# A change to a kernel

A Trainium2 kernel in raw Bass. Each change is traced through the code before it is run; then its result is given, and at the end why.

## The inputs

From the reference program:

~~~python
kernel_name = 'mk_lm_tower_d1_tok_ids256_r4_e03eda'
~~~

The reference program's inputs, by name, type and shape:

~~~text
x: int32 [4, 512]
mask_BSS_b0_1: bool [4, 512, 512]
fside_BSS_rel_dist: float32 [4, 512, 512]
L0_tok_atom_embed: float32 [100, 64]
L0_tok_neighbor_embed: float32 [100, 64]
L0_tok_w_rd: float32 [64]
L0_tok_w1: float32 [128, 64]
L0_tok_b1: float32 [64]
L0_tok_gamma: float32 [64]
L0_tok_beta: float32 [64]
L0_tok_w2: float32 [64, 64]
L0_tok_b2: float32 [64]
L0_attn_pos_phases: float32 [4096, 32]
L0_attn_window_deltas: float32 [5]
L0_attn_mc_w: float32 [64, 64]
L0_attn_mc_b: float32 [64]
L0_attn_hop_w1: float32 [96, 64]
L0_attn_hop_b1: float32 [64]
L0_attn_hop_w2: float32 [64, 132]
L0_attn_hop_b2: float32 [132]
L0_attn_cpe_w: float32 [64, 32]
L0_attn_cpe_b: float32 [32]
L0_attn_ve_w: float32 [64, 64]
L0_attn_ve_b: float32 [64]
L0_attn_kce_w: float32 [64, 64]
L0_attn_kce_b: float32 [64]
L0_attn_ksk_w1: float32 [128, 64]
L0_attn_ksk_b1: float32 [64]
L0_attn_ksk_w2: float32 [64, 32]
L0_attn_ksk_b2: float32 [32]
L0_attn_sg_w1: float32 [64, 32]
L0_attn_sg_b1: float32 [32]
L0_attn_sg_w2: float32 [32, 1]
L0_attn_sg_b2: float32 [1]
L0_attn_ln_g: float32 [64]
L0_attn_ln_b: float32 [64]
L0_attn_out_w: float32 [64, 64]
L0_attn_out_b: float32 [64]
L0_ffn_Wg: float32 [64, 8]
L0_ffn_bg: float32 [8]
L0_ffn_W1: float32 [8, 64, 128]
L0_ffn_b1: float32 [8, 128]
L0_ffn_W2: float32 [8, 128, 64]
L0_ffn_b2: float32 [8, 64]
~~~

## The kernel

This version passes the check below. Parts that the changes do not touch are left out, as marked.

~~~python
from contextlib import ExitStack
import numpy as np
import concourse.bass as bass
from concourse import mybir
F32 = mybir.dt.float32
F32R = mybir.dt.float32r
BF16 = mybir.dt.bfloat16
U8 = mybir.dt.uint8
I8 = mybir.dt.int8
I32 = mybir.dt.int32
ALU = mybir.AluOpType
ACT = mybir.ActivationFunctionType
AX_X = mybir.AxisListType.X
P = 128
B, L, D = 4, 512, 64
NG, NH_ = 2, 2
NC = L // P
ATOMS = 100
PH, H, W = 32, 4, 5
# ... lines 20 to 24 left out
TWO_PI = 6.283185
# ... lines 26 to 32 left out
EARLY = [("atom_T1", D + 1, ATOMS), ("neigh_T", D, ATOMS), ("w1a_b1", D + 1, D), ("w1b", D, D),
         ("w_rd", D, 1), ("part_id", P, 1), ("gamma", P, 1), ("beta", P, 1), ("w2_bd", P, P),
         ("b2_rows", P, D), ("ident", P, P), ("tri", P, P), ("half_ones", P, NH_)]
FOLD = [("pp_tok", P, NC * PH), ("deltas", P, W), ("kce_T_bd", P, P), ("ksk1c_bd", P, P), ("ksk1c_dup", D, P),
        ("kce_b", D, 1), ("ksk_b1", P, 1), ("vk_bd", P, VK), ("vk_b", P, VK), ("ln_g", P, 1), ("out_bd", P, P),
        ("ln_b", D, P), ("out_w", D, D), ("out_b", P, D)]
# ... lines 39 to 44 left out
ORDER = ("T0 T0 T0 T1 T0 T1 T0 T0 T1 T0 T1 P0 P0 T1 P0 T1 Q0 P0 T1 W0 P0 Q0 P1 Q0 Q0 P1 Q0 Q0 Q0 Q0 P1 C0 P1 "
         "P1 C0 Q1 C0 Q1 C0 C0 Q1 C0 C0 Q1 C0 C0 X0 Q1 X0 Q1 X0 C1 Q1 X0 X0 Q1 C1 X0 C1 X0 C1 X0 C1 X0 C1 X0 "
         "C1 X0 C1 X0 C1 X0 X0 X1 X0 X0 X1 X0 X0 X0 X1 X0 X0 X0 X1 X0 X0 X1 X1 X1 X1 X1 X0 X1 X1 X1 X1 X1 X1 "
         "X1 X1 X1 X1 X1 X1 X1 X1 X1 X1").split()
# ... lines 49 to 60 left out
def tower(nc, ids, dist, mask, early, folded, late, ffn, mrows, out):
# ... lines 62 to 65 left out
    with ExitStack() as ctx:
        def sb(name, shape, dt=F32):
            return ctx.enter_context(nc.sbuf_tensor(name, shape, dt))
        def sem(name):
            return ctx.enter_context(nc.semaphore(name))
        bank = [ctx.enter_context(nc.psum_tensor(f"bank{i}", [P, 512], F32)) for i in range(8)]
        early_sb = sb("early_sb", [P, early_n])
        late_sb = sb("late_sb", [P, late_n])
        ffn_sb = sb("ffn_sb", [P, ffn_n])
        fold_sb = sb("fold_sb", [P, fold_n])
        def view(tile, table):
            return {k: tile[0:r, a:b] for k, (r, a, b) in table.items()}
        K = view(early_sb, early_at) | view(late_sb, late_at) | view(ffn_sb, ffn_at) | view(fold_sb, fold_at)
        ones = sb("ones", [P, 512])
        invpos = sb("invpos", [P, L])
# ... lines 81 to 86 stand in the diff
        ksk_bias = sb("ksk_bias", [P, 1])
        outw_g = sb("outw_g", [P, P])
        row_bias = sb("row_bias", [P, D])
        NA = NC * PH + W
        ang = sb("ang", [P, NA])
        ang_n = sb("ang_n", [P, NA])
        ang_abs = sb("ang_abs", [P, NA])
# ... lines 94 to 101 left out
        onehot = sb("onehot", [ATOMS, B * L])
        neigh = sb("neigh", [P, B, NC, D])
        dist_sb = sb("dist_sb", [P, B, NC, L])
        mask_in = sb("mask_in", [P, B, NC, L // 4], I32)
        mask_sb = mask_in[:, :, :, :].bitcast(U8)
        sq = sb("sq", [P, 8, D + 1])
        sq_c = sb("sq_c", [P, L])
# ... lines 109 to 115 stand in the diff
        rs_u = sb("rs_u", [P, 40])
        rs_q = sb("rs_q", [P, 40])
        rs_w = sb("rs_w", [P, 40])
        st_c = sb("st_c", [P, 8])
        rs_y = sb("rs_y", [P, 40])
        proj = sb("proj", [P, 5, L])
        x_t, cx, hop_g, ksk_g, sg_g = [proj[0:n, i] for i, n in enumerate((P, P, P, P, 2 * SGH))]
        vk = sb("vk", [P, NG, NC, VK])
        vk_flat = vk[:, 1].rearrange("p c k -> p (c k)")
        f_t, hn = vk_flat[:, 0:L], vk_flat[:, L:2 * L].rearrange("p (c f d) -> p c f d", f=NH_, d=D)
        kph = sb("kph", [P, NG, 2, 8, PH])
        kph_abs = sb("kph_abs", [P, 2, 8, PH])
        zg = sb("zg", [P, NG, 40])
        tg = sb("tg", [P, NG, 40])
        gate = sb("gate", [P, NG, 8])
        gsum = sb("gsum", [P, NG, 8])
# ... lines 132 to 136 left out
        gcr = sb("gcr", [P, NG, 8])
# ... lines 138 to 146 left out
        feat = sb("feat", [P, NG, 2, 8, P])
        dist_flat = dist_sb[:, :, :, :].rearrange("p b c l -> p (b c l)")
        q_t = dist_flat[:, 0:1024].rearrange("p (c f i) -> p c f i", f=NH_, i=P)
        k_t = dist_flat[:, 1024:2048].rearrange("p (c f i) -> p c f i", f=NH_, i=P)
        s_m = dist_flat[:, 2048:3072].rearrange("p (a k f i) -> p a k f i", a=2, k=2, i=P)
        state = dist_flat[:, 3072:3072 + 3 * P].rearrange("p (c d) -> p c d", d=P)
        comb = dist_flat[:, 3584:4096].rearrange("p (c f d) -> p c f d", f=NH_, d=D)
        cc_t = dist_flat[:, 4608:5120]
        t_c = dist_flat[:, 5120:7168].rearrange("p (g t q) -> p g t q", g=NG, t=8)
        th = dist_flat[:, 7168:8192].rearrange("p (t q) -> p t q", t=8)
        h3 = sb("h3", [P, NG, NC, NH_, D])
        xhl = sb("xhl", [P, 8, D + P], F32R)
        x2 = hc
        x2_t = sb("x2_t", [P, L])
        xp1 = [sb(f"xp1_{g}", [P, 8 * P], F32R) for g in range(NG)]
        xp2 = [sb(f"xp2_{g}", [P, 8 * P], F32R) for g in range(NG)]
# ... lines 163 to 165 left out
        best = sb("best", [P, 8])
        mask_flat = mask_in[:, :, :, :].rearrange("p b c l -> p (b c l)").bitcast(F32)
        rest_in = mask_flat[:, 0:1024]
        picked = slice(MASK_AT, MASK_AT + MASK_ROWS)
        hid = sb("hid", [P, HB, 512])
        y_t = proj[:, 3:5]
        early_in, ids_in, fold_in, late_in, ffn_in = [sem(n + "_in") for n in ("early", "ids", "fold", "late", "ffn")]
# ... lines 173 to 188 stand in the diff
        turn_bank = (6, 4)
        block = ctx.enter_context(nc.Block())
        def v8(t):
            return t.rearrange("p c f d -> p (c f) d")
        def bc(t, n):
            return t.unsqueeze(2).broadcast_to([P, t.shape[1], n])
        def bc_rows(t, n):
            return t.unsqueeze(2).broadcast_to([t.shape[0], t.shape[1], n])
        def rows_bc(t, n):
            return t.unsqueeze(1).broadcast_to([P, n, t.shape[1]])
        def b3(i):
            return bank[i][:, :].rearrange("p (t d) -> p t d", d=D)
        def pair(t, c):
            return t[:, c, :, :].rearrange("p f d -> p (f d)")
# ... lines 203 to 207 left out
        def _(sp):
# ... lines 209 to 220 left out
            sp.wait_ge(S["dist_masked"], 2 * B)
            sp.dma_start(rest_in, mrows).then_inc(ffn_in, 16)
            for g in range(NG):
                for k in range(2):
                    sp.wait_ge(S["y_set"], 2 * g + k + 1)
                    for f in range(NH_):
# ... lines 227 to 230 left out
        def _(pool):
            nc.gpsimd.iota(invpos[:, :], [[1, L]], base=1, channel_multiplier=0,
                           allow_small_or_imprecise_dtypes=True).then_inc(S["pos_set"], 1)
            nc.gpsimd.memset(ones[:, :], 1.0).then_inc(S["ones_set"], 1)
            nc.gpsimd.memset(half_pi[:, :], PI / 2).then_inc(S["ones_set"], 1)
            nc.gpsimd.memset(sq[:, :, D:D + 1], EPS).then_inc(S["ones_set"], 1)
            one = xhl[:, :, 2 * D:2 * D + MASK_ROWS].bitcast(F32)
            nc.gpsimd.memset(one[:, :, 0:1], 1.0).then_inc(S["ones_set"], 1)
            nc.gpsimd.memset(one[:, :, 1:], 0.0).then_inc(S["ones_set"], 1)
            flags = xhl[:, :, 2 * D + MASK_ROWS:].bitcast(F32)
            nc.gpsimd.memset(flags[:, :, 2 * E:2 * E + 1], 1.0).then_inc(S["ones_set"], 1)
            nc.gpsimd.memset(flags[:, :, 2 * E + 1:], 0.0).then_inc(S["ones_set"], 1)
            def token(g):
                for f in range(NH_):
                    b = 2 * g + f
                    pool.wait_ge(dist_in[b], 32)
                    for c in range(NC):
                        diag = mask_sb[:, b, c, c * P:(c + 1) * P].bitcast(I8)
                        nc.gpsimd.affine_select(out=diag, in_=diag, compare_op=ALU.not_equal, fill=0.0, base=0,
                                                pattern=[[-1, P]], channel_multiplier=1).then_inc(S["diag_off"], 1)
# ... lines 251 to 255 left out
                if g == 0:
                    pool.wait_ge(S["trig_set"], 2)
                    for n in range(NG):
                        for f in range(NH_):
                            for k, trig in ((0, ang_cos), (1, ang_sin)):
                                dst = feat[:, n, 1, :, k * PH:(k + 1) * PH].rearrange("p (c f) q -> p c f q", f=2)[:, :, f]
                                nc.gpsimd.tensor_copy(dst, trig[:, 0:NC * PH].rearrange("p (c q) -> p c q", q=PH)
                                                      ).then_inc(S["kang_set"], 1)
                yield
            def project(g):
                yield
                pool.wait_ge(S["fused_set"], 1)
                pool.wait_ge(S["x_set"], g + 1)
                pool.wait_ge(S["xt_mm"], g + 1)
                nc.gpsimd.tensor_tensor(v8(x[:, g]), v8(h[:, g]), v8(x[:, g]), ALU.add).then_inc(pool_step, 1)
                pool.wait_ge(pool_step, g + 1)
                nc.gpsimd.tensor_tensor(v8(x[:, g]), v8(x[:, g]), rows_bc(row_bias[:, :], 8),
                                        ALU.add).then_inc(S["hx_set"], 1)
# ... lines 274 to 290 left out
        def _(act):
            def token(g):
                if g:
                    yield
                act.wait_ge(S["neigh_mm"], g + 1)
                nc.scalar.copy(neigh[:, 2 * g:2 * g + 2].rearrange("p b c d -> p (b c) d"),
                               b3(5 if g == 0 else 7)).then_inc(S["neigh_set"], 1)
# ... lines 298 to 300 left out
                act.wait_ge(S["h1_mm"], g + 1)
                if g:
                    act.wait_ge(S["h1t_mm"], g)
                nc.scalar.copy(h1_t[:, :], bank[4][:, :]).then_inc(S["h1_copied"], 1)
                yield
                act.wait_ge(S["h1t_mm"], g + 1)
                if g:
                    act.wait_ge(S["x_set"], g)
                nc.scalar.activation(sq[:, :, 0:D], b3(6), ACT.Square, scale=D ** -0.5).then_inc(S["h1_sq"], 1)
                yield
                act.wait_ge(S["hn_mm"], g + 1)
                if g:
                    act.wait_ge(S["h2_mm"], g)
# ... lines 314 to 321 stand in the diff
                    act.wait_ge(S["trig_abs"], 1)
                    nc.scalar.activation(ang_sin[:, :], ang[:, :], ACT.Sin).then_inc(S["trig_set"], 1)
                    nc.scalar.activation(ang_cos[:, :], ang_abs[:, :], ACT.Sin, bias=half_pi[:, :],
                                         scale=-1.0).then_inc(S["trig_set"], 1)
                yield
            def project(g):
# ... lines 328 to 349 left out
                nc.scalar.activation(tg[:, g], zg[:, g], ACT.Tanh, scale=0.5).then_inc(S["tg_set"], 1)
# ... lines 351 to 362 left out
            def queries(g):
# ... lines 364 to 368 left out
                for k in range(2):
                    for n, src, bias, scale in ((3, kph[:, g, k], None, TWO_PI / 2), (2, kph_abs[:, k], half_pi, -TWO_PI / 2)):
                        ins = nc.scalar.activation(feat[:, g, k, :, n * PH:(n + 1) * PH], src, ACT.Sin, scale=scale,
# ... lines 372 to 377 left out
                for k in range(2):
# ... lines 379 to 381 left out
                    nc.scalar.activation(q_sc[:, 1, 4 * k:4 * k + 4], th[:, 4 * k:4 * k + 4], ACT.Sin,
                                         scale=TWO_PI / 2).then_inc(S["sin_set"], 1)
                    act.wait_ge(S["tha_set"], 2 * g + k + 1)
                    nc.scalar.activation(q_sc[:, 0, 4 * k:4 * k + 4], thn[:, 4 * k:4 * k + 4], ACT.Sin,
                                         bias=half_pi[:, :], scale=-TWO_PI / 2).then_inc(S["cos_set"], 1)
# ... lines 387 to 389 left out
            def chunks(g):
# ... lines 391 to 400 left out
                                   bank[6 + k][:, :]).then_inc(S["qtr_set"], 1)
                yield
                yield
                yield
                yield
                yield
# ... lines 407 to 413 stand in the diff
                yield
                yield
            def weights(g):
                act.wait_ge(ffn_in, 32)
                nc.scalar.copy(eb2[picked, 0:D], K["e_b2"][picked, :]).then_inc(S["b2_hi"], 1)
                nc.scalar.copy(w1lo[:, :], rest_in).then_inc(S["w1_hi"], 1)
# ... lines 420 to 427 stand in the diff
                yield
                for k in range(2):
                    act.wait_ge(S["xp1_mm"], 2 * g + k + 1)
                    nc.scalar.copy(xp1[g][:, 512 * k:512 * k + 512], bank[x_bank[g] + k][:, :]).then_inc(S["xp1_set"], 1)
                yield
                yield
                for k in range(2):
                    act.wait_ge(S["xp2_mm"], 2 * g + k + 1)
                    nc.scalar.copy(xp2[g][:, 512 * k:512 * k + 512], bank[x_bank[g] + k][:, :]).then_inc(S["xp2_set"], 1)
                yield
                def copy_y(k):
                    act.wait_ge(S["y_mm"], 8 * g + 4 * k + 4)
                    if g:
                        act.wait_ge(S["yt_mm"], k + 1)
                    nc.scalar.copy(y_t[:, k], bank[2][:, :]).then_inc(S["y_copied"], 1)
                for n in range(19):
                    if n == 10:
                        copy_y(0)
                    if n < 16:
                        at = 16 * g + n
                        act.wait_ge(S["hid_mm"], at + 1)
                        if at >= HB:
                            act.wait_ge(S["y_mm"], (at - HB) // 2 + 1)
                        nc.scalar.activation(hid[:, at % HB], bank[hid_bank[at % 3]][:, :], ACT.Gelu).then_inc(S["hid_set"], 1)
# ... lines 452 to 456 left out
        def _(pe):
            ident = K["ident"]
# ... lines 459 to 464 left out
            def token(g):
                if g == 0:
                    pe.wait_ge(S["ids_set"], 2)
                    for n in range(B):
                        nc.tensor.matmul(bank[n][0:ATOMS, :], pick_bf[:, n * ATOMS:(n + 1) * ATOMS], ids_bf[:, :],
                                         start=True, stop=True).then_inc(S["spread_mm"], 1)
                    pe.wait_ge(S["w1_centred"], 2)
                    nc.tensor.matmul(bank[6][0:ATOMS, 0:D], K["atom_T1"], w1ac[:, :], start=True, stop=True)
                    nc.tensor.matmul(bank[6][0:ATOMS, D:2 * D], K["neigh_T"], w1bc[:, :], start=True,
                                     stop=True).then_inc(S["tables_mm"], 1)
                    pe.wait_ge(S["tables_set"], 1)
                    pe.wait_ge(S["onehot_set"], 4)
                if g:
                    yield
                for t in range(8):
                    at = (8 * g + t) * P
                    mm = nc.tensor.matmul(b3(5 if g == 0 else 7)[:, t], onehot[:, at:at + P], tables[:, D:2 * D],
                                          start=True, stop=True)
                mm.then_inc(S["neigh_mm"], 1)
                if g == 0:
                    yield
                if g:
                    pe.wait_ge(S["h1_copied"], g)
                def rows(f):
                    return bank[4][f * D:(f + 1) * D, :]
                for f in range(NH_):
# ... lines 491 to 494 left out
                pe.wait_ge(S["neigh_set"], g + 1)
                for j in range(NC):
                    for f in range(NH_):
                        b = 2 * g + f
                        if j % 2 == 0:
                            pe.wait_ge(S["dist_masked"], 2 * b + j // 2 + 1)
                        mm = nc.tensor.matmul(rows(f), neigh[:, b, j], dist_sb[:, b, j], start=False,
                                              stop=(j == NC - 1), skip_group_check=True)
                mm.then_inc(S["h1_mm"], 1)
                if g == 0:
                    fold()
                yield
                pe.wait_ge(S["h1_copied"], g + 1)
                if g:
                    pe.wait_ge(S["h1_norm"], g)
                for c in range(NC):
                    mm = nc.tensor.transpose(bank[6][:, c * P:(c + 1) * P], h1_t[:, c * P:(c + 1) * P], ident)
# ... lines 512 to 529 stand in the diff
                pe.wait_ge(late_in, 16)
                pe.wait_ge(S["x_set"], g + 1)
                if g:
                    pe.wait_ge(S["gate_read"], g)
                for c in range(NC):
                    mm = nc.tensor.transpose(bank[0][:, c * P:(c + 1) * P], pair(x[:, g], c), ident)
                mm.then_inc(S["xt_mm"], 1)
# ... lines 537 to 596 left out
            def chunks(g):
                pe.wait_ge(S["k_feat"], 2 * g + 2)
                pe.wait_ge(S["kang_set"], 8)
                if g == 0:
                    pe.wait_ge(S["h_set"], NG)
                pe.wait_ge(S["h3_set"], g) if g else pe.wait_ge(S["h1_copied"], NG)
                if g:
                    pe.wait_ge(S["var_read"], g)
                for k in range(2):
                    for t in range(4):
                        mm = nc.tensor.transpose(bank[4 + k][:, t * P:(t + 1) * P], feat[:, g, 1, 4 * k + t], ident)
                    mm.then_inc(S["ktr_mm"], 1)
                yield
                pe.wait_ge(S["q_sum"], 2 * g + 2)
# ... lines 611 to 621 stand in the diff
                    mm.then_inc(S["qtr_mm"], 1)
                yield
                def scores(c):
                    at = g * NC + c
                    pe.wait_ge(S["qtr_set"], 2 * g + c // 2 + 1)
                    pe.wait_ge(S["ktr_set"], 2 * g + 2)
                    if c:
# ... lines 629 to 634 left out
                    for f in range(NH_):
                        mm = nc.tensor.matmul(bank[5][:, f * P:(f + 1) * P], k_t[hi, c, f], q_t[hi, c, f], start=True, stop=True)
                    mm.then_inc(S["s_mm"], 1)
                def chunk_state(c):
# ... lines 639 to 642 left out
                    for f in range(NH_):
# ... lines 644 to 648 left out
                def outputs(c):
# ... lines 650 to 654 left out
                    for f in range(NH_):
                        nc.tensor.matmul(out_rows(c, f), vk[:, g, c, f * D:(f + 1) * D], s_m[:, c % 2, 0, f],
                                         start=True, stop=False, skip_group_check=True)
                    for f in range(NH_):
                        mm = nc.tensor.matmul(out_rows(c, f), values(g)[:, c, f], s_m[:, c % 2, 1, f],
                                              start=False, stop=(c == 0), skip_group_check=True)
                    if c:
                        for f in range(NH_):
# ... lines 663 to 671 left out
                    outputs(c)
                    if c < NC - 1:
                        yield
                yield
                pe.wait_ge(S["comb_sq"], g + 1)
                for c in range(NC):
                    mm = nc.tensor.matmul(bank[4][:, c * NH_:(c + 1) * NH_], sq_c[:, c * P:(c + 1) * P], K["half_ones"],
# ... lines 679 to 703 stand in the diff
                    mm = nc.tensor.matmul(bank[i + 3][:, c * 2 * E:(c + 1) * 2 * E], x2_t[:, c * P:(c + 1) * P], K["wg_bd"],
                                          start=True, stop=True)
                mm.then_inc(S["score_mm"], 1)
                yield
                pe.wait_ge(S["xhl_set"], g + 1)
                f32 = xhl[:].bitcast(F32)
                for n in range(2):
                    for t in range(4):
                        mm = nc.tensor.transpose(bank[i + n][:, t * P:(t + 1) * P], f32[:, 4 * n + t, 0:2 * D], ident)
                    mm.then_inc(S["xp1_mm"], 1)
                yield
                yield
                pe.wait_ge(S["mask_set"], g + 1)
                for n in range(2):
                    pe.wait_ge(S["xp1_set"], 2 * g + n + 1)
                    for t in range(4):
                        mm = nc.tensor.transpose(bank[i + n][:, t * P:(t + 1) * P], f32[:, 4 * n + t, D:D + P], ident)
                    mm.then_inc(S["xp2_mm"], 1)
                yield
                pe.wait_ge(S["w1_hi"], 2)
                pe.wait_ge(S["w1_lo"], 1)
                if g == 0:
                    pe.wait_ge(S["score_read"], 1)
                def hidden(n):
                    k, e = n // E, n % E
                    if n == 0:
                        pe.wait_ge(S["xp2_set"], 2 * g + 1)
                    if n == E or (n == 1 and g == 0):
                        pe.wait_ge(S["xp2_set"], 2 * g + 2)
                    if n >= 3 or g:
                        pe.wait_ge(S["hid_set"], 16 * g + n - 2)
# ... lines 735 to 737 left out
                    nc.tensor.matmul(o, w1lo[:, e * HID:(e + 1) * HID], xp2[g][:, toks], start=False,
                                     stop=True).then_inc(S["hid_mm"], 1)
                def back(n):
                    k, e = n // E, n % E
                    at = 16 * g + n
                    if e == 0:
                        if g or k:
                            pe.wait_ge(S["y_copied"], 2 * g + k)
                        pe.wait_ge(S["b2_lo"], 1)
                        nc.tensor.matmul(bank[2][:, :], eb2[picked, :], xp2[g][picked, k * 512:(k + 1) * 512],
                                         start=True, stop=False)
                    pe.wait_ge(S["hid_set"], at + 2)
                    for j in range(2):
                        mm = nc.tensor.matmul(bank[2][j * D:(j + 1) * D, :], K["e_w2"][:, (e + j) * D:(e + j + 1) * D],
                                              hid[:, (at + j) % HB], start=False, stop=(e == E - 2))
                    mm.then_inc(S["y_mm"], 1)
                def turn(k):
                    pe.wait_ge(S["y_copied"], 2 * g + k + 1)
# ... lines 756 to 761 stand in the diff
                for n in range(19):
                    if n < 16:
                        hidden(n)
                    if n >= 3 and n % 2:
                        back(n - 3)
                    if g and n == 12:
                        turn(0)
# ... lines 769 to 775 left out
        def _(dve):
            steps = [0]
            def link(ins):
                steps[0] += 1
                ins.then_inc(dve_step, 1)
                dve.wait_ge(dve_step, steps[0])
            def magnitude(dst, src):
                return nc.vector.tensor_scalar(dst.bitcast(I32), src.bitcast(I32), 0x7FFFFFFF, None, ALU.bitwise_and)
            def rsqrt(out_ap, n, source=rs_v):
# ... lines 785 to 787 left out
                link(nc.vector.tensor_tensor(u, a, v, ALU.mult))
                link(nc.vector.tensor_scalar(a, u, 0.375, -1.25, ALU.mult, ALU.add))
                link(nc.vector.tensor_tensor(a, a, u, ALU.mult))
                link(nc.vector.scalar_tensor_tensor(out=y, in0=a, scalar=1.875, in1=y, op0=ALU.add, op1=ALU.mult))
                link(nc.vector.tensor_tensor(a, y, y, ALU.mult))
                link(nc.vector.scalar_tensor_tensor(out=a, in0=a, scalar=-0.5, in1=v, op0=ALU.mult, op1=ALU.mult))
# ... lines 794 to 803 stand in the diff
                dve.wait_ge(ids_in, 16)
                nc.vector.tensor_copy(ids_bf[:, :], ids_sb).then_inc(S["ids_set"], 1)
                dve.wait_ge(early_in, 16)
                nc.vector.tensor_copy(pick_bf.rearrange("k (b a) -> k b a", b=B), bc_rows(K["ident"][0:B, 0:B], ATOMS)).then_inc(S["ids_set"], 1)
                nc.vector.tensor_reduce(w_mean[:, 0:1], K["w1a_b1"], AX_X, ALU.add)
                link(nc.vector.tensor_reduce(w_mean[0:D, 1:2], K["w1b"], AX_X, ALU.add))
                link(nc.vector.tensor_scalar(w_mean[:, 0:1], w_mean[:, 0:1], -1.0 / D, None, ALU.mult))
                link(nc.vector.tensor_scalar(w_mean[0:D, 1:2], w_mean[0:D, 1:2], -1.0 / D, None, ALU.mult))
# ... lines 812 to 817 stand in the diff
                                            K["part_id"][0:ATOMS, :], None, ALU.is_equal).then_inc(S["onehot_set"], 1)
                dve.wait_ge(S["tables_mm"], 1)
                nc.vector.tensor_copy(tables[:, :], bank[6][0:ATOMS, 0:2 * D]).then_inc(S["tables_set"], 1)
            def mask_batch(b):
                dve.wait_ge(dist_in[b], 32)
                dve.wait_ge(S["diag_off"], NC * (b + 1))
                for k in range(2):
                    rows = slice(2 * k, 2 * k + 2)
                    nc.vector.tensor_tensor(dist_sb[:, b, rows], dist_sb[:, b, rows], mask_sb[:, b, rows],
                                            ALU.mult).then_inc(S["dist_masked"], 1)
            def constants():
                dve.wait_ge(S["ones_set"], 5)
# ... lines 830 to 834 left out
                link(nc.vector.tensor_scalar(ang_n[:, :], ang_n[:, :], ROUND, None, ALU.subtract))
# ... lines 836 to 841 left out
                nc.vector.tensor_scalar(half_turn[:].rearrange("p c q -> p (c q)"), ang[:, 0:n2], 1.0 / np.pi, None, ALU.mult)
                link(nc.vector.tensor_tensor(d_exp[:, :], K["deltas"], K["deltas"], ALU.mult))
                link(nc.vector.tensor_scalar(d_exp[:, :], d_exp[:, :], -0.5, None, ALU.mult))
            def folded_weights():
                for wide in (K["vk_bd"], K["vk_b"]):
                    blocks = wide[:, 0:4 * D].rearrange("p (k d) -> p k d", d=D)
# ... lines 848 to 857 stand in the diff
                if g == 0:
                    tok_tables()
                mask_batch(2 * g)
                yield
                mask_batch(2 * g + 1)
                yield
                if g == 0:
                    constants()
                yield
                dve.wait_ge(S["h1_sq"], g + 1)
                variance(sq)
                rsqrt(st_r[:, :], 8)
                nc.vector.tensor_tensor(v8(hn[:]), b3(6), bc(st_r[:, :], D), ALU.mult).then_inc(S["h1_norm"], 1)
# ... lines 871 to 884 stand in the diff
                    folded_weights()
                dve.wait_ge(late_in, 16)
                dve.wait_ge(S["xt_set"], g + 1)
                if g:
                    dve.wait_ge(S["ksk_mm"], g)
                link(nc.vector.tensor_tensor_scan(cx[:, :], ones[:, :], x_t[:, :], 0.0, ALU.mult, ALU.add))
# ... lines 891 to 899 left out
                nc.vector.tensor_tensor(zg[:, g, 0:32].rearrange("p (t h) -> p t h", h=H),
                                        bank[1][:, 0:32].rearrange("p (t h) -> p t h", h=H), rows_bc(K["hop_b2w"], 8), ALU.add)
# ... lines 902 to 907 left out
                gate2 = gate[:, g].rearrange("p (c f) -> p c f", f=2).unsqueeze(3).broadcast_to([P, NC, NH_, D])
# ... lines 909 to 911 left out
                for k, i in ((0, 2), (1, 3)):
                    dve.wait_ge(S["center_mm"], 2 * g + k + 1)
                    nc.vector.tensor_tensor(t_c[:, g, 4 * k:4 * k + 4], bank[i][:, :].rearrange("p (t q) -> p t q", q=P),
                                            rows_bc(K["hop_b2c"], 4), ALU.add).then_inc(S["center_set"], 1)
                yield
                dve.wait_ge(S["st_mm"], g + 1)
                nc.vector.tensor_tensor(kph[:, g, 1], bank[1][:, 0:256].rearrange("p (t q) -> p t q", q=PH),
                                        rows_bc(K["ksk_b2"], 8), ALU.add).then_inc(S["st_set"], 1)
# ... lines 920 to 922 left out
            def queries(g):
# ... lines 924 to 927 left out
                nc.vector.tensor_tensor(wexp[:], wden[:, :].unsqueeze(2).broadcast_to([P, 32, W]),
                                        rows_bc(d_exp[:, :], 32), ALU.mult).then_inc(S["w_pre"], 1)
# ... lines 930 to 945 left out
                nc.vector.tensor_reduce(wden[:, :], wexp[:], AX_X, ALU.add)
                link(nc.vector.tensor_tensor(wtmp[:], wexp[:], rows_bc(ang_cos[:, NC * PH:], 32), ALU.mult))
                nc.vector.tensor_reduce(csum[:, 0], wtmp[:], AX_X, ALU.add)
                link(nc.vector.tensor_tensor(wexp[:], wexp[:], rows_bc(ang_sin[:, NC * PH:], 32), ALU.mult))
                link(nc.vector.tensor_reduce(csum[:, 1], wexp[:], AX_X, ALU.add))
# ... lines 951 to 969 left out
                nc.vector.tensor_tensor(stored_q, stored_q, bc(gcr[:, g], D), ALU.mult).then_inc(S["stored_q"], 1)
# ... lines 971 to 979 left out
                for k in range(2):
                    tiles = slice(4 * k, 4 * k + 4)
                    t3 = th[:, tiles].rearrange("p t (h q) -> p (t h) q", q=PH)
                    link(nc.vector.tensor_tensor(t3, t3, bc(phi[:, 16 * k:16 * k + 16], PH), ALU.add))
                    if g:
                        dve.wait_ge(S["cos_set"], 2 * g)
                    link(nc.vector.tensor_scalar(thn[:, tiles], th[:, tiles], 2 * ROUND, 2 * ROUND, ALU.add, ALU.subtract))
                    nc.vector.tensor_tensor(th[:, tiles], th[:, tiles], thn[:, tiles], ALU.subtract).then_inc(S["th_set"], 1)
                    dve.wait_ge(S["th_set"], 2 * g + k + 1)
                    magnitude(thn[:, tiles], th[:, tiles]).then_inc(S["tha_set"], 1)
                    yield
                dve.wait_ge(S["mag_set"], g + 1)
                for k in range(2):
                    for n, trig, done in ((1, "sin_set", "q_sin"), (0, "cos_set", "q_cos")):
                        dve.wait_ge(S[trig], 2 * g + k + 1)
                        q3 = q_sc[:, n, 4 * k:4 * k + 4].rearrange("p t (h q) -> p (t h) q", q=PH)
                        nc.vector.tensor_tensor(q3, q3, bc(mag[:, 16 * k:16 * k + 16], PH), ALU.mult).then_inc(S[done], 1)
                yield
                for k in range(2):
                    tiles = slice(4 * k, 4 * k + 4)
                    dve.wait_ge(S["q_sin"], 2 * g + k + 1)
                    dve.wait_ge(S["q_cos"], 2 * g + k + 1)
                    for n in (1, 0):
                        ins = nc.vector.tensor_tensor(q_sc[:, n, tiles, 0:2 * PH], q_sc[:, n, tiles, 0:2 * PH],
                                                      q_sc[:, n, tiles, 2 * PH:4 * PH], ALU.add)
                    link(ins)
                    for n in range(2):
                        ins = nc.vector.tensor_tensor(feat[:, g, 0, tiles, n * PH:(n + 1) * PH], q_sc[:, n, tiles, 0:PH],
                                                      q_sc[:, n, tiles, PH:2 * PH], ALU.add)
                    ins.then_inc(S["q_sum"], 1)
                yield
            def chunks(g):
# ... lines 1012 to 1034 left out
                for c in range(1, NC):
                    masked(c)
                    chunk_state(c - 1)
                    yield
                yield
                dve.wait_ge(S["var_mm"], g + 1)
                nc.vector.tensor_scalar(rs_v[:, 0:8], bank[4][:, 0:8], EPS, None, ALU.add).then_inc(S["var_read"], 1)
# ... lines 1042 to 1053 stand in the diff
                dve.wait_ge(S["w1_hi"], 1)
                nc.vector.tensor_tensor(w1lo[0:MASK_AT, :], rest_in[0:MASK_AT, :], w1lo[0:MASK_AT, :].bitcast(F32),
# ... lines 1056 to 1069 stand in the diff
                nc.vector.tensor_tensor(xhl[:, :, 0:D], v8(x2[:]), xhl[:, :, D:2 * D].bitcast(F32),
                                        ALU.subtract).then_inc(S["xhl_set"], 1)
                yield
                yield
                dve.wait_ge(S["score_mm"], g + 1)
                nc.vector.tensor_tensor(score[:], bank[x_bank[g] + 3][:, 0:64].rearrange("p (t e) -> p t e", e=E),
                                        bc(st_r[:, :], E), ALU.mult).then_inc(S["score_read"], 1)
                dve.wait_ge(S["score_read"], g + 1)
                link(nc.vector.tensor_tensor(score[:], score[:], rows_bc(K["bg"], 8), ALU.add))
                chosen = [sel, sel2]
                for k in range(2):
                    link(nc.vector.tensor_reduce(best[:, :], score[:], AX_X, ALU.max))
                    link(nc.vector.tensor_tensor(chosen[k][:], score[:], bc(best[:, :], E), ALU.is_equal))
                    link(nc.vector.tensor_tensor(chosen[k][:], chosen[k][:], rows_bc(K["tie"], 8), ALU.mult))
                    link(nc.vector.tensor_reduce(best[:, :], chosen[k][:], AX_X, ALU.max))
                    link(nc.vector.tensor_tensor(chosen[k][:], rows_bc(K["tie"], 8), bc(best[:, :], E), ALU.is_equal))
# ... lines 1086 to 1088 left out
                flags = xhl[:, :, 2 * D + MASK_ROWS:]
                link(nc.vector.tensor_tensor(flags[:, :, E:2 * E], sel[:], sel2[:], ALU.add))
                nc.vector.tensor_scalar(flags[:, :, 0:E], flags[:, :, E:2 * E].bitcast(F32), -1.0,
                                        1.0, ALU.mult, ALU.add).then_inc(S["mask_set"], 1)
                yield
                yield
                def output(k):
# ... lines 1096 to 1105 stand in the diff
                if g == 0:
                    output(0)
                output(1)
                yield
            follow({"T": token, "P": project, "Q": queries, "C": chunks, "W": weights, "X": experts})
def kernel(x, mask_BSS_b0_1, fside_BSS_rel_dist, L0_tok_atom_embed, L0_tok_neighbor_embed, L0_tok_w_rd, L0_tok_w1,
           L0_tok_b1, L0_tok_gamma, L0_tok_beta, L0_tok_w2, L0_tok_b2, L0_attn_pos_phases, L0_attn_window_deltas,
# ... lines 1113 to 1139 left out
    early = pack(EARLY, {
# ... lines 1141 to 1144 left out
        "w2_bd": bd(L0_tok_w2), "b2_rows": row(L0_tok_b2), "ident": np.eye(P, dtype=f),
        "tri": np.triu(np.ones((P, P), f)),
        "half_ones": (np.arange(P)[:, None] // D == np.arange(NH_)[None, :]).astype(f)})
    parts = {
# ... lines 1149 to 1160 left out
        "ln_g": col(L0_attn_ln_g, 2), "out_bd": bd(L0_attn_out_w), "ln_b": np.tile(col(L0_attn_ln_b), (1, P)),
        "out_w": arr(L0_attn_out_w), "out_b": row(L0_attn_out_b)}
# ... lines 1163 to 1185 left out
~~~

## The check

Each version is built for the chip and then run in the instruction-level simulator with its race detector on. The run must end, and the outputs must be finite and agree with the reference within bounds. A version can fail by a data race, a semaphore race, a deadlock, NaN or inf, wrong values, a read of memory that it has not written, or a refusal by the build. The simulator fills memory that was never written with NaN and refuses most reads of bytes that still belong to an earlier tile. The race detector takes semaphore waits and drains, with what follows from them, as order. Queue order serves between TensorE's matmuls and transposes, except in the row-tile case below; on another engine it does not order a compute instruction's write after an earlier compute instruction's read, whatever the distance. It also counts as data races, when nothing orders them, two engines on one PSUM bank and 32-partition quadrant, reads included; two matmuls from different row tiles of one tiling mode into one bank and quadrant; and two Pool instructions in which different Q7 cores both read or both write the same 16 partitions, the cores being counted from each operand's start partition. A wait on an engine's compute instruction covers its earlier compute instructions. Most reads of SBUF or PSUM bytes last written under another tensor's name are refused, padding included.

## Change 1, to the kernel above

~~~diff
--- before.py
+++ after.py
@@ -81,6 +81,13 @@
         w_mean = sb("w_mean", [D + 1, 2])
         w1ac = sb("w1ac", [D + 1, D])
         w1bc = sb("w1bc", [D, D])
+        w2c_bd = sb("w2c_bd", [P, P])
+        w2_mean = sb("w2_mean", [P, NH_])
+        b2c_rows = sb("b2c_rows", [P, D])
+        shift = sb("shift", [P, 2])
+        out_mean = sb("out_mean", [P, NH_])
+        h_mean = sb("h_mean", [P, NG, 8])
+        tok_mean = sb("tok_mean", [P, NG, 8])
         tables = sb("tables", [ATOMS, 2 * D])
         half_pi = sb("half_pi", [P, 1])
         wk_bd = sb("wk_bd", [P, P])
@@ -109,7 +116,6 @@
         h = sb("h", [P, NG, NC, NH_, D])
         hc = sb("hc", [P, NC, NH_, D])
         x = sb("x", [P, NG, NC, NH_, D])
-        st_sum = sb("st_sum", [P, 8])
         st_r = sb("st_r", [P, 8])
         rs_v = sb("rs_v", [P, 40])
         rs_a = sb("rs_a", [P, 40])
@@ -173,16 +179,16 @@
         dist_in = [sem(f"dist_in{b}") for b in range(B)]
         stored = sem("stored")
         dve_step, pool_step = sem("dve_step"), sem("pool_step")
-        names = """pos_set ones_set w1_centred tables_mm tables_set ids_set spread_mm onehot_set neigh_mm neigh_set diag_off
-            dist_masked h1_mm h1_copied h1t_mm h1_sq h1_norm hn_mm f_set h2_mm h_set x_centred x_sq x_set
+        names = """pos_set ones_set w1_centred w2_centred out_centred tables_mm tables_set ids_set spread_mm onehot_set neigh_mm neigh_set diag_off
+            dist_masked h1_mm h1_copied h1t_mm h1_sq h1_norm hn_mm f_set h2_mm h_set h_mean_set x_sq x_set
             trig_abs trig_set kang_set fold_mm fold_set fused_set
             xt_mm xt_set cx_set hop_mm hop_set sg_mm sg_set vk_mm vk_set z_mm zg_set tg_set ksk_mm ksk_set
             center_mm center_set center_tanh st_mm st_set kq_tanh st_tanh gate_set gate_mm gate_read
             w_pre w_exp at_arg at_set kph_abs_set k_feat th_set tha_set sin_set cos_set q_sum phi_set mag_set q_cos q_sin
             ktr_mm ktr_set qtr_mm qtr_set s_mm s_masked state_mm state_set out_mm comb_sq var_mm var_read values_set th_base gcr_set stored_q
-            cct_set attn_mm h3_set hx_set
-            x2_centred x2_sq x2t_mm x2t_set xhl_set xp1_mm xp1_set score_mm score_read mask_set xp2_mm xp2_set w1_hi w1_lo
-            hid_mm hid_set b2_hi b2_lo y_mm y_copied yt_mm y_set""".split()
+            cct_set attn_mm h3_set tok_mean_set hx_set
+            x2_sq x2t_mm x2t_set xhl_set xp1_mm xp1_set score_mm score_read mask_set xp2_mm xp2_set w1_hi w1_lo
+            hid_mm hid_set y_base b2_hi b2_lo y_mm y_copied yt_mm y_set""".split()
         S = {n: sem(n) for n in names}
         hid_bank = (0, 1, 3)
         x_bank = (0, 4)
@@ -314,8 +320,8 @@
                 nc.scalar.activation(f_t[:, :], bank[7][:, :], ACT.Silu, bias=K["beta"],
                                      scale=K["gamma"]).then_inc(S["f_set"], 1)
                 yield
-                act.wait_ge(S["x_centred"], g + 1)
-                nc.scalar.activation(sq[:, :, 0:D], v8(hc[:]), ACT.Square, scale=D ** -0.5).then_inc(S["x_sq"], 1)
+                act.wait_ge(S["h_set"], g + 1)
+                nc.scalar.activation(sq[:, :, 0:D], v8(h[:, g]), ACT.Square, scale=D ** -0.5).then_inc(S["x_sq"], 1)
                 yield
                 if g == 0:
                     act.wait_ge(S["ones_set"], 7)
@@ -407,7 +413,7 @@
                 act.wait_ge(S["out_mm"], NC * (g + 1))
                 if g:
                     act.wait_ge(S["var_mm"], g)
-                    act.wait_ge(S["attn_mm"], g)
+                    act.wait_ge(S["attn_mm"], 2 * g)
                 nc.scalar.activation(sq_c[:, :], bank[7][:, :], ACT.Square, scale=D ** -0.5).then_inc(S["comb_sq"], 1)
                 nc.scalar.copy(cc_t[:, :], bank[7][:, :]).then_inc(S["cct_set"], 1)
                 yield
@@ -420,8 +426,8 @@
                 nc.scalar.copy(w1hi[:, :], K["e_w1"]).then_inc(S["w1_hi"], 1)
                 yield
             def experts(g):
-                act.wait_ge(S["x2_centred"], g + 1)
-                nc.scalar.activation(sq[:, :, 0:D], v8(x2[:]), ACT.Square, scale=D ** -0.5).then_inc(S["x2_sq"], 1)
+                act.wait_ge(S["h3_set"], g + 1)
+                nc.scalar.activation(sq[:, :, 0:D], v8(h3[:, g]), ACT.Square, scale=D ** -0.5).then_inc(S["x2_sq"], 1)
                 act.wait_ge(S["x2t_mm"], g + 1)
                 nc.scalar.copy(x2_t[:, :], bank[x_bank[g]][:, :]).then_inc(S["x2t_set"], 1)
                 yield
@@ -512,18 +518,23 @@
                 mm.then_inc(S["h1t_mm"], 1)
                 yield
                 pe.wait_ge(S["h1_norm"], g + 1)
-                pe.wait_ge(S["f_set"], g) if g else pe.wait_ge(S["neigh_set"], 2)
+                pe.wait_ge(S["h_set"], g) if g else pe.wait_ge(S["neigh_set"], 2)
                 for c in range(NC):
                     mm = nc.tensor.transpose(bank[7][:, c * P:(c + 1) * P], pair(hn, c), ident)
                 mm.then_inc(S["hn_mm"], 1)
                 yield
                 pe.wait_ge(S["f_set"], g + 1)
+                pe.wait_ge(S["w2_centred"], 2)
                 if g:
                     pe.wait_ge(S["h_set"], g)
                 for c in range(NC):
-                    mm = nc.tensor.matmul(bank[5][:, c * P:(c + 1) * P], f_t[:, c * P:(c + 1) * P], K["w2_bd"],
+                    mm = nc.tensor.matmul(bank[5][:, c * P:(c + 1) * P], f_t[:, c * P:(c + 1) * P], w2c_bd[:, :],
                                           start=True, stop=True)
                 mm.then_inc(S["h2_mm"], 1)
+                for c in range(NC):
+                    mm = nc.tensor.matmul(bank[7][:, c * NH_:(c + 1) * NH_], f_t[:, c * P:(c + 1) * P], w2_mean[:, :],
+                                          start=True, stop=True)
+                mm.then_inc(S["h_mean_set"], 1)
                 yield
                 yield
             def project(g):
@@ -611,11 +622,10 @@
                 pe.wait_ge(S["stored_q"], g + 1)
                 if g:
                     pe.wait_ge(S["state_set"], 3 * g)
-                    pe.wait_ge(S["comb_sq"], g)
-                    pe.wait_ge(S["cct_set"], g)
+                    pe.wait_ge(S["tok_mean_set"], g)
                 else:
                     pe.wait_ge(S["h1_norm"], NG)
-                    pe.wait_ge(S["f_set"], NG)
+                    pe.wait_ge(S["h_set"], NG)
                 for k in range(2):
                     for t in range(4):
                         mm = nc.tensor.transpose(bank[6 + k][:, t * P:(t + 1) * P], feat[:, g, 0, 4 * k + t], ident)
@@ -679,25 +689,32 @@
                                           start=True, stop=True)
                 mm.then_inc(S["var_mm"], 1)
                 pe.wait_ge(S["cct_set"], g + 1)
+                pe.wait_ge(S["out_centred"], 2)
                 for c in range(NC):
                     mm = nc.tensor.matmul(bank[5][:, c * P:(c + 1) * P], cc_t[:, c * P:(c + 1) * P], outw_g[:, :],
                                           start=True, stop=True)
                 mm.then_inc(S["attn_mm"], 1)
+                for c in range(NC):
+                    mm = nc.tensor.matmul(bank[7][:, c * NH_:(c + 1) * NH_], cc_t[:, c * P:(c + 1) * P], out_mean[:, :],
+                                          start=True, stop=True)
+                mm.then_inc(S["attn_mm"], 1)
                 yield
                 yield
             def weights(g):
                 yield
             def experts(g):
                 i = x_bank[g]
-                pe.wait_ge(S["x2_centred"], g + 1)
+                pe.wait_ge(S["h3_set"], g + 1)
                 if g == 0:
                     pe.wait_ge(S["gate_read"], NG)
                     pe.wait_ge(S["st_set"], NG)
                 for c in range(NC):
-                    mm = nc.tensor.transpose(bank[i][:, c * P:(c + 1) * P], pair(x2, c), ident)
+                    mm = nc.tensor.transpose(bank[i][:, c * P:(c + 1) * P], pair(h3[:, g], c), ident)
                 mm.then_inc(S["x2t_mm"], 1)
                 yield
                 pe.wait_ge(S["x2t_set"], g + 1)
+                if g:
+                    pe.wait_ge(S["tok_mean_set"], g + 1)
                 if g == 0:
                     pe.wait_ge(S["center_set"], 2 * NG)
                 for c in range(NC):
@@ -756,6 +773,7 @@
                     if g == 0:
                         pe.wait_ge(S["state_set"], 3 * NG)
                         pe.wait_ge(S["score_read"], NG)
+                        pe.wait_ge(S["tok_mean_set"], NG)
                     for c in range(4):
                         mm = nc.tensor.transpose(bank[turn_bank[g] + k][:, c * P:(c + 1) * P], y_t[:, k, c * P:(c + 1) * P], ident)
                     mm.then_inc(S["yt_mm"], 1)
@@ -794,10 +812,6 @@
                 link(nc.vector.scalar_tensor_tensor(out=out_ap, in0=a, scalar=1.5, in1=y, op0=ALU.add, op1=ALU.mult))
             def variance(squares):
                 link(nc.vector.tensor_reduce(rs_v[:, 0:8], squares[:, :, :], AX_X, ALU.add))
-            def centre(dst, src, done):
-                link(nc.vector.tensor_reduce(st_sum[:, :], src, AX_X, ALU.add))
-                nc.vector.scalar_tensor_tensor(out=dst, in0=bc(st_sum[:, :], D), scalar=-1.0 / D, in1=src,
-                                               op0=ALU.mult, op1=ALU.add).then_inc(S[done], 1)
             def tok_tables():
                 dve.wait_ge(S["pos_set"], 1)
                 link(nc.vector.reciprocal(invpos[:, :], invpos[:, :]))
@@ -812,6 +826,15 @@
                 nc.vector.tensor_scalar(w1ac[:, :], K["w1a_b1"], w_mean[:, 0:1], None, ALU.add).then_inc(S["w1_centred"], 1)
                 nc.vector.tensor_scalar(w1bc[:, :], K["w1b"], w_mean[0:D, 1:2], K["w_rd"], ALU.add,
                                         ALU.mult).then_inc(S["w1_centred"], 1)
+                halves = K["w2_bd"].rearrange("p (b d) -> p b d", d=D)
+                link(nc.vector.tensor_reduce(w2_mean[:, :], halves, AX_X, ALU.add))
+                link(nc.vector.tensor_scalar(w2_mean[:, :], w2_mean[:, :], 1.0 / D, None, ALU.mult))
+                nc.vector.tensor_tensor(w2c_bd[:, :].rearrange("p (b d) -> p b d", d=D), halves, bc(w2_mean[:, :], D),
+                                        ALU.subtract).then_inc(S["w2_centred"], 1)
+                link(nc.vector.tensor_reduce(shift[:, 0:1], K["b2_rows"], AX_X, ALU.add))
+                link(nc.vector.tensor_scalar(shift[:, 0:1], shift[:, 0:1], 1.0 / D, None, ALU.mult))
+                nc.vector.tensor_scalar(b2c_rows[:, :], K["b2_rows"], shift[:, 0:1], None,
+                                        ALU.subtract).then_inc(S["w2_centred"], 1)
                 for n in range(4):
                     dve.wait_ge(S["spread_mm"], n + 1)
                     nc.vector.tensor_scalar(onehot[:, n * 512:(n + 1) * 512], bank[n][0:ATOMS, :],
@@ -848,10 +871,12 @@
                     link(nc.vector.tensor_reduce(vk_mean[:, :], blocks, AX_X, ALU.add))
                     link(nc.vector.tensor_scalar(vk_mean[:, :], vk_mean[:, :], -1.0 / D, None, ALU.mult))
                     link(nc.vector.tensor_tensor(blocks, blocks, bc(vk_mean[:, :], D), ALU.add))
-                nc.vector.tensor_scalar(outw_g[:, :], K["out_bd"], K["ln_g"], None, ALU.mult)
                 dve.wait_ge(S["fold_mm"], 1)
-                nc.vector.tensor_tensor(row_bias[:, :], bank[3][:, P + 64:P + 64 + D], K["out_b"],
-                                        ALU.add).then_inc(S["fused_set"], 1)
+                link(nc.vector.tensor_tensor(row_bias[:, :], bank[3][:, P + 64:P + 64 + D], K["out_b"], ALU.add))
+                link(nc.vector.tensor_reduce(shift[:, 1:2], row_bias[:, :], AX_X, ALU.add))
+                link(nc.vector.tensor_scalar(shift[:, 1:2], shift[:, 1:2], 1.0 / D, None, ALU.mult))
+                nc.vector.tensor_scalar(row_bias[:, :], row_bias[:, :], shift[:, 1:2], None,
+                                        ALU.subtract).then_inc(S["fused_set"], 1)
                 nc.vector.tensor_tensor(ksk_bias[:, :], bank[3][:, P:P + 1], K["ksk_b1"], ALU.add)
                 nc.vector.tensor_copy(wk_bd[:, :], bank[3][:, 0:P]).then_inc(S["fold_set"], 1)
             def token(g):
@@ -871,14 +896,16 @@
                 yield
                 yield
                 dve.wait_ge(S["h2_mm"], g + 1)
-                nc.vector.tensor_tensor(v8(h[:, g]), b3(5), rows_bc(K["b2_rows"], 8), ALU.add).then_inc(S["h_set"], 1)
-                dve.wait_ge(S["h_set"], g + 1)
-                centre(v8(hc[:]), v8(h[:, g]), "x_centred")
+                if g == 0:
+                    dve.wait_ge(S["w2_centred"], 2)
+                link(nc.vector.tensor_tensor(v8(h[:, g]), b3(5), rows_bc(b2c_rows[:, :], 8), ALU.add))
+                dve.wait_ge(S["h_mean_set"], g + 1)
+                nc.vector.tensor_copy(h_mean[:, g], bank[7][:, 0:8]).then_inc(S["h_set"], 1)
                 yield
                 dve.wait_ge(S["x_sq"], g + 1)
                 variance(sq)
                 rsqrt(st_r[:, :], 8)
-                nc.vector.tensor_tensor(v8(x[:, g]), v8(hc[:]), bc(st_r[:, :], D), ALU.mult).then_inc(S["x_set"], 1)
+                nc.vector.tensor_tensor(v8(x[:, g]), v8(h[:, g]), bc(st_r[:, :], D), ALU.mult).then_inc(S["x_set"], 1)
                 yield
             def project(g):
                 if g == 0:
@@ -1042,12 +1069,23 @@
                 dve.wait_ge(S["var_read"], g + 1)
                 rsqrt(st_c[:, :], 8)
                 yield
-                dve.wait_ge(S["attn_mm"], g + 1)
+                dve.wait_ge(S["attn_mm"], 2 * g + 1)
                 link(nc.vector.tensor_tensor(v8(comb[:]), b3(5), bc(st_c[:, :], D), ALU.mult))
                 dve.wait_ge(S["hx_set"], g + 1)
                 nc.vector.tensor_tensor(v8(h3[:, g]), v8(comb[:]), v8(x[:, g]), ALU.add).then_inc(S["h3_set"], 1)
+                dve.wait_ge(S["attn_mm"], 2 * g + 2)
+                link(nc.vector.tensor_tensor(tok_mean[:, g], bank[7][:, 0:8], st_c[:, :], ALU.mult))
+                nc.vector.scalar_tensor_tensor(out=tok_mean[:, g], in0=tok_mean[:, g], scalar=shift[:, 0:1], in1=h_mean[:, g],
+                                               op0=ALU.add, op1=ALU.add).then_inc(S["tok_mean_set"], 1)
                 yield
             def weights(g):
+                link(nc.vector.tensor_scalar(outw_g[:, :], K["out_bd"], K["ln_g"], None, ALU.mult))
+                halves = outw_g[:, :].rearrange("p (b d) -> p b d", d=D)
+                link(nc.vector.tensor_reduce(out_mean[:, :], halves, AX_X, ALU.add))
+                nc.vector.tensor_scalar(out_mean[:, :], out_mean[:, :], 1.0 / D, None, ALU.mult).then_inc(S["out_centred"], 1)
+                link(nc.vector.tensor_tensor(shift[:, 0:1], shift[:, 0:1], shift[:, 1:2], ALU.add))
+                dve.wait_ge(S["out_centred"], 1)
+                nc.vector.tensor_tensor(halves, halves, bc(out_mean[:, :], D), ALU.subtract).then_inc(S["out_centred"], 1)
                 dve.wait_ge(S["b2_hi"], 1)
                 nc.vector.tensor_tensor(eb2[picked, D:2 * D], K["e_b2"][picked, :], eb2[picked, 0:D].bitcast(F32),
                                         ALU.subtract).then_inc(S["b2_lo"], 1)
@@ -1056,14 +1094,15 @@
                                         ALU.subtract).then_inc(S["w1_lo"], 1)
                 yield
             def experts(g):
-                dve.wait_ge(S["h3_set"], g + 1)
-                centre(v8(x2[:]), v8(h3[:, g]), "x2_centred")
                 yield
                 dve.wait_ge(S["x2_sq"], g + 1)
                 variance(sq)
                 rsqrt(st_r[:, :], 8)
                 dve.wait_ge(S["x2t_mm"], g + 1)
-                link(nc.vector.tensor_tensor(v8(x2[:]), v8(x2[:]), bc(st_r[:, :], D), ALU.mult))
+                dve.wait_ge(S["h3_set"], g + 1)
+                if g:
+                    dve.wait_ge(S["xp1_mm"], 2 * g)
+                link(nc.vector.tensor_tensor(v8(x2[:]), v8(h3[:, g]), bc(st_r[:, :], D), ALU.mult))
                 if g:
                     dve.wait_ge(S["xp2_mm"], 2 * g)
                 link(nc.vector.tensor_copy(xhl[:, :, D:2 * D], v8(x2[:])))
@@ -1096,10 +1135,15 @@
                     dve.wait_ge(S["yt_mm"], 2 * g + k + 1)
                     yt = bank[turn_bank[g] + k][:, :].rearrange("p (c j d) -> p j c d", j=2, d=D)
                     tiles = slice(4 * k, 4 * k + 4)
-                    link(nc.vector.tensor_tensor(v8(h[:, g])[:, tiles], yt[:, 1], v8(h3[:, g])[:, tiles], ALU.add))
+                    dve.wait_ge(S["y_base"], g + 1)
+                    link(nc.vector.tensor_tensor(v8(h[:, g])[:, tiles], yt[:, 1], v8(h[:, g])[:, tiles], ALU.add))
                     nc.vector.tensor_tensor(v8(h[:, g])[:, tiles], yt[:, 0], v8(h[:, g])[:, tiles],
                                             ALU.add).then_inc(S["y_set"], 1)
                 for n in range(-1, 18):
+                    if n == (6 if g else 16):
+                        dve.wait_ge(S["tok_mean_set"], g + 1)
+                        dve.wait_ge(S["hx_set"], g + 1)
+                        nc.vector.tensor_tensor(v8(h[:, g]), v8(h3[:, g]), bc(tok_mean[:, g], D), ALU.add).then_inc(S["y_base"], 1)
                     if g and n == 12:
                         output(0)
                     yield
~~~

### Trace

1. The diff, hunk by hunk.
 - Tiles: adds `w2c_bd`, `w2_mean`, `b2c_rows`, `shift`, `out_mean`, `h_mean`, `tok_mean`; drops `st_sum`.
 - Names: adds `w2_centred`, `out_centred`, `h_mean_set`, `tok_mean_set`, `y_base`; drops `x_centred`, `x2_centred`.
 - ACT: token squares `h`, experts squares `h3`, chunks waits `attn_mm` at 2g.
 - PE token: `hn` waits `h_set`; h2 uses `w2c_bd`; mean matmuls go to bank 7 columns 0:8.
 - PE chunks: new guards for banks 6 and 7, `out_centred` wait, mean matmuls into bank 7.
 - PE experts: transposes `h3`; `tok_mean_set` waits before the bank 7 score and before `turn`.
 - DVE: `centre` removed; centred weights in `tok_tables`, `folded_weights` and `weights`; `h_mean`, `tok_mean` and `y_base` added.

2. Algebra. `w2_mean[p,b]` is the mean of one 64-column block of `w2_bd`, so `w2c_bd` gives zero-mean rows, and `b2c_rows` removes the bias mean. Hence `h` is centred and `x = h * st_r` equals the old `hc * st_r`. The Pool adds centred `h`, zero-mean `x` and centred `row_bias`; `comb` comes from centred `outw_g`. So `h3` is centred. The removed mean is `h_mean`, plus `shift[:,0:1]` (b2 mean plus row_bias mean after W0), plus bank 7 times `st_c`. `tok_mean` is that sum, and `y_base` adds it to `h3` before y. The score uses transposed `h3` scaled by `st_r`, as the old centred value was. The values agree.

3. DVE setup order. Each reduce and scale of `w2_mean` and `shift` is inside `link`, so its reader follows a wait. Does W0's write of `shift[:,0:1]` race the unlinked read that makes `b2c_rows`? Later `link` waits lie between, and a wait covers earlier instructions of that engine. In W0 the `out_mean` write is followed by `dve.wait_ge(S["out_centred"], 1)` before `halves` is rewritten, and PE waits for 2. `shift[:,1:2]` is linked in `folded_weights`, run in P0, and ORDER puts P0 before W0. `b2c_rows` is read after `w2_centred` reaches 2. Closed.

4. Bank 7 in token. g=0: hn(0) waits `neigh_set` 2, so ACT has read neigh(1). The mean matmuls follow `f_set` 1, so ACT's read for `f_t` is over. DVE waits `h_mean_set` 1, copies, and raises `h_set`. hn(1) then waits `h_set` 1 before writing bank 7. g=1: the mean matmuls wait `f_set` 2, and chunks(0) waits `h_set` NG before its transposes. Bank 5 is read in a linked add before `h_set`. No two engines meet on bank 7.

5. Is `f_t` overwritten while the mean matmuls still read it? ACT's g=1 write waits only `h2_mm` 1 and `hn_mm` 2, and `h2_mm` is raised before the mean matmuls. But hn(1) waits `h_set` 1, which follows `h_mean_set` 1, so `hn_mm` 2 carries the order. `vk[:, 1]` shares these bytes: its operand `x_t` for g=1 comes after `x_set` 2, hence after `h_set` 2 and `h_mean_set` 2. The exact vk write is left out, but that data dependence suffices.

6. Does hn(1) waiting on `h_set` 1 make a cycle? In PE's token, hn is segment 5 and h2 segment 6. ORDER begins T0 T0 T0 T1 T0 T1 T0 T0 T1 T0 T1: h2(0) is the sixth T0, and hn(1) falls at the fifth T1 by plain counting, later. Plain counting also puts hn(0), the fifth T0, after neigh(1), the second T1, as hn(0)'s wait for `neigh_set` 2 needs.

7. DVE's `h_set` 1 is in the sixth T0, before the fifth T1, and needs `f_set` 1 and `w2_centred` 2 through h2, and `h_mean_set` 1. No cycle shows.

8. `sq` reuse. x_sq(g) waits `h_set`, raised after DVE's linked h1 variance of that group. h1_sq(1) waits `x_set` 1, after the x variance. x2_sq(0) waits `h3_set` 1, after all token variances in DVE order. For x2_sq(1), `h3_set` 2 comes in the ninth C1, while X0's variance is in the second X0, earlier on DVE. Covered.

9. Chunks. The mean matmuls write bank 7 after `cct_set`, the later of ACT's two reads of it. DVE reads it after `attn_mm` 2g+2, linked, then raises `tok_mean_set`. chunks(1) waits `tok_mean_set` 1 before banks 6 and 7; bank 5 is guarded by `h3_set` 1. ACT waits `attn_mm` 2 before rewriting `cc_t`, so both matmul groups of g=0 are done. DVE's counts are 1, 2 and then 3, 4, all raised by PE in order. `scalar_tensor_tensor` takes a [P,1] fp32 scalar, and the bank 7 product has one PSUM input, as the Trainium skill's PSUM page allows.

10. Experts. The g=1 score goes to bank 7 (4+3) and waits `tok_mean_set` 2. `turn` for g=0 uses banks 6 and 7 and waits NG of it; `score_read` NG was already required there and is later, so no new cycle. x2 is written after `x2t_mm`; its only shown readers are the DVE's xhl operations, covered by later links. Transposes of `h3` read a tile written once, under its own name.

11. `y_base`. The DVE experts body has 25 segments and ORDER holds 25 X0 and 25 X1. n==16 for g=0 is X0's segment 23; n==6 for g=1 is X1's segment 13. X0's 23rd precedes X1's fifth, so the increments come as 1, then 2. Outputs follow in segment 25 for g=0 and from n==12 for g=1. Rewriting `h` needs the Pool's read finished (`hx_set` g+1) and ACT's (`x_sq`, waited in token). Both hold; `h3` is covered by `tok_mean_set`.

12. Space grows by about 0.9 KiB per partition and semaphores by a net three. Left-out lines could still name `st_sum` or a dropped semaphore; nothing printed does.

13. Forecast: no fault follows from the printed lines. The riskiest access is the extra read of `f_t` after `h2_mm` has been raised; `pe.wait_ge(S["h_set"], g)` before hn(1), with ACT's wait on `hn_mm`, closes it. A pass is expected.

Verdict before the run: it passes the check (chance of passing: 88 in 100).

### Result

The version passed the check. It also gave the right result on a Trainium2 chip.

## Why change 1 passed

A near version failed with a data race:

~~~text
PsumBankConflict: PSUM bank conflict (core 0): PE WRITE(bank7) and the earlier DVE READ(bank7) both use PSUM bank 7, partitions 0-31, and nothing orders them: the earlier instruction is DVE instruction #329 and engine PE is only synchronized with DVE instructions through #328.
Prior Instruction I-1742 : DVE TensorTensor wait:S[attn_mm]>=4 out=[dt.float32@tok_mean_set+8:[[16, 128], [1, 8]]] in=[dt.float32@bank7_set:[[512, 128], [1, 8]], dt.float32@st_c_set:[[8, 128], [1, 8]]] op=AluOpType.mult  update:S[dve_step]++1
[cut]
~~~

From that version to this one:

~~~diff
--- before.py
+++ after.py
@@ -714,4 +714,6 @@
                 yield
                 pe.wait_ge(S["x2t_set"], g + 1)
+                if g:
+                    pe.wait_ge(S["tok_mean_set"], g + 1)
                 if g == 0:
                     pe.wait_ge(S["center_set"], 2 * NG)
~~~

In group 1 the score matmuls write `bank[i + 3]`. With `x_bank = (0, 4)` that is bank 7, where this change also puts the attention means. DVE reads those means after `dve.wait_ge(S["attn_mm"], 2 * g + 2)`, and only after it has raised `h3_set`. PE's `pe.wait_ge(S["h3_set"], g + 1)` therefore covers DVE only up to the `h3` add. `x2t_set` comes from ACT and adds nothing about the later read. The line that closes it is `pe.wait_ge(S["tok_mean_set"], g + 1)` under `if g:`. That semaphore rises on the DVE instruction after the read, so waiting on it covers the read.

The near version lacks exactly that wait. Its message names the read: DVE #329, `attn_mm>=4`, output at `tok_mean_set+8`, input `bank7_set`, with PE synchronized only through #328. By program order #328 is likely the `h3_set` add. The printed message cuts off the PE instruction; it is likely a group 1 score matmul.

The deciding rule is the check's and the message's: two engines on one PSUM bank and quadrant need an order. The Trainium skill's PSUM page gives the hardware error `PSUM_COLLISION` for accesses that overlap in time. Group 0 scores into bank 3, so it needs no such wait.

The trace in hindsight. The forecast was right. Step 10 decided it: it places the g=1 score in bank 7 and names the `tok_mean_set` 2 wait, the line the near version lacks. Step 13 ranks the `f_t` read as riskiest; its closure through `hn(1)` and `h_set` holds, but the near version's message concerns step 10's access.

Recounted: 25 segments with `n` in segment n+7, 25 X0 and 25 X1, and a net three semaphores all agree.

Step 7 rests on the left-out `follow`, step 5 partly on the unseen vk write, and the ninth C1 in step 8 on left-out chunk lines. The pass settles the doubts about the schedule and about leftover names in the simulator; the reported chip result is separate evidence.

To carry over. When a change gives a PSUM bank an extra reader, check the next write to that bank by another engine, for each group's bank index. A wait on a semaphore the reading engine raised before that read does not cover it.
